# A change to a kernel

A Trainium2 kernel in raw Bass. Each change is traced through the code before it is run; then its result is given, and at the end why.

## The inputs

From the reference program:

~~~python
kernel_name = 'mk_pixart_seq_d1_seqx_r2_222b25'
~~~

The reference program's inputs, by name, type and shape:

~~~text
x: float32 [16, 256, 512]
cond_1024: float32 [16, 512]
ctx_1024: float32 [16, 256, 512]
L0_xcond_ln1_w: float32 [1024, 512]
L0_xcond_ln1_b: float32 [1024]
L0_xcond_ln2_w: float32 [1024, 512]
L0_xcond_ln2_b: float32 [1024]
L0_xcond_ln3_w: float32 [1024, 512]
L0_xcond_ln3_b: float32 [1024]
L0_xcond_qkv_w: float32 [1536, 512]
L0_xcond_sa_out_w: float32 [512, 512]
L0_xcond_q_w: float32 [512, 512]
L0_xcond_k_w: float32 [512, 512]
L0_xcond_v_w: float32 [512, 512]
L0_xcond_ca_out_w: float32 [512, 512]
L0_xcond_ffn_w1: float32 [2048, 512]
L0_xcond_ffn_b1: float32 [2048]
L0_xcond_ffn_w2: float32 [512, 2048]
L0_xcond_ffn_b2: float32 [512]
~~~

## The kernel

This version passes the check below. Parts that the changes do not touch are left out, as marked.

~~~python
from contextlib import ExitStack
import concourse.bass as bass
import numpy as np
from concourse import mybir
F32 = mybir.dt.float32
F32R = mybir.dt.float32r
ACT = mybir.ActivationFunctionType
ALU = mybir.AluOpType
AX = mybir.AxisListType
P = 128
EPS = 1e-5
ROPE_BASE = 10000.0
MATS = "qkvo"
KC = 4
T = 2
LAG = 13
WARM_START, WARM_X = 14, 14
LOW = 5
EARLY = 8
BY_ACT = 2
NE = 3
def stage_order(B):
    N = 2 * B
    places = {}
    def put(place, *step):
        places.setdefault(place, []).append(step)
    def weight_rows(place, rows, gap, lead):
        for n, row in enumerate(rows):
            put(place + gap * n - lead, "w_load", *row)
            put(place + gap * n, "w_high", *row)
            put(place + gap * n + LOW, "w_low", *row)
    def layer_rows(layer, m):
        return [(layer, m, c) for c in range(KC)]
    def spread(first, count, units):
        last = {}
        for n, unit in enumerate(units):
            place = first + n * count // len(units)
            put(place, *unit)
            last[unit[:4]] = place
        return last
    def project(m, i, t):
        return [("project", m, i, t, c) for c in range(KC)]
    def turns(last):
        for step, place in last.items():
            put(place + 5, "rope_high", *step[1:])
            put(place + 7, "rope_low", *step[1:])
            put(place + 7, "spill", *step[1:])
    def shares(*stretches):
        last = {}
        for first, count, units in stretches:
            last.update(spread(first, count, units))
        return last
# ... lines 53 to 114 left out
        if i == N - 2:
            weight_rows(p + 2, [("ffn", k, 0) for k in (4, 0, 2, 5, 6, 7, 1, 3)], 6, 15)
    for G in range(2 * N):
        turn = 32 if G < 2 * B else 30
        for n, kind in ((24, "log"), (25, "max_split"), (turn, "max_turn"), (turn + 1, "max_copy"), (turn + 2, "max_rows")):
            put(24 * G + n, kind, G)
    for quad in range(2, 4 * N):
        put(12 * quad - 20, "stack", "k", quad)
        put(12 * quad - 17, "stack", "q", quad)
    for G in range(2 * N):
        place = 3 * (8 * G + LAG + 8) + 2
        for n, kind in enumerate(("mix", "o_split", "o_low")):
            put(place + n, kind, G)
    rows = {m: layer_rows(0, m) for m in MATS}
    yield ("warm", WARM_START)
    yield ("ones",)
    for h in range(2):
        yield ("mod_load", 0, h, None)
        if h == 0:
# ... lines 134 to 143 left out
    def split(m, cs):
        for c in cs:
            yield ("w_high", *rows[m][c])
            yield ("w_low", *rows[m][c])
    def rotated(m, t):
        for kind in ("rope_high", "rope_low", "spill"):
            yield (kind, m, 0, t)
# ... lines 151 to 168 left out
    yield from (step for step in early if step[0] == "stats")
    for c in range(KC - 1):
        yield ("w_high", *rows["v"][c])
    yield from project("k", 0, 0)
    yield from (step for step in early if step[0] == "norm")
    yield from rotated("k", 0)
    yield ("w_high", *rows["v"][KC - 1])
    yield from project("q", 0, 0)
    yield from (step for step in early if step[0] == "scale")
    yield from rotated("q", 0)
    yield ("stack", "k", 0)
    for c in range(2):
        yield ("w_low", *rows["v"][c])
    yield from project("k", 0, 1)
    yield ("stack", "q", 0)
    yield from rotated("k", 1)
    for c in range(2, KC):
        yield ("w_low", *rows["v"][c])
    x_turns = [step for step in early if step[0] in turns_of_x]
    yield from project("q", 0, 1)
# ... lines 189 to 197 left out
    HEADS = 16 * N
# ... lines 199 to 212 left out
def block_kernel(nc, x, condT, ctxT, lnT, lnb, attnT, w1T, b1, w2T, b2, cos, sin, pick, ident_in, x1, x2, out):
    B, L, D = x.shape
    H = 2 * pick.shape[1]
    HD = D // H
    HALF = HD // 2
    F = b1.shape[1] * P
    HG = H // 2
    FC = F // P
    ROWS = 3 * HD
    OH = 4
    MROWS = ROWS + 2
    N_ITEMS = 2 * B
    order = list(stage_order(B))
    kinds = {}
    nth = {}
    for step in order:
        kinds[step[0]] = kinds.get(step[0], 0) + 1
        nth[step] = kinds[step[0]]
    products, raw_turn = {}, {}
    for step in order:
# ... lines 233 to 244 left out
    NW = 4
    slot_loads, turn = [0] * NW, 0
    for step in order:
# ... lines 248 to 257 left out
    for step in order:
        if step in raw_turn:
# ... lines 260 to 263 left out
    for step in order:
# ... lines 265 to 269 left out
    NB = 3
    score_users = [step for step in order if step[0] in ("scores", "weigh", "max_turn", "mix")]
    score_turn = {step: n for n, step in enumerate(score_users)}
    NS = 5
    with ExitStack() as whole:
        turned = {m: nc.dram_tensor(f"{m}_turned", (2, D, 2, L), F32, kind="Internal").ap() for m in "qk"}
        def sem(name):
            return whole.enter_context(nc.semaphore(name))
        def keep(name, shape, dt=F32):
            return whole.enter_context(nc.sbuf_tensor(name, shape, dt))
        ident = keep("ident", [P, P])
# ... lines 281 to 288 left out
        def early_hidden(c):
            return v_kept[c // 2][:, c % 2, :]
        def hidden_row(k):
            c = k // 2
            if k % 2 == 0:
                return w1T[:, c * P:(c + 1) * P].rearrange("(k p) f -> p k f", p=P)
            return w2T[c * P:(c + 1) * P, :]
        def hidden_view(k, raw):
            return raw.rearrange("p (k f) -> p k f", k=KC) if k % 2 == 0 else raw
        w_split = sem("w_split")
        with ExitStack() as stage:
            def sb(name, shape, dt=F32):
                return stage.enter_context(nc.sbuf_tensor(name, shape, dt))
# ... lines 302 to 315 left out
            NT = 2
            rot_hi, rot_lo = (sb(f"rot_{part}", [P, NT, 2, L], F32R) for part in ("hi", "lo"))
            NQ = 6
            qT = sb("qT", [MROWS, NQ, OH, L], F32R)
            kT = sb("kT", [MROWS, NQ, OH, L], F32R)
            NV = 3
            v_sb = [sb(f"v_sb{n}", [P, T, D]) if n == (N_ITEMS - 1) % NV else v_kept[(N_ITEMS - 2 - n) % NV == 0] for n in range(NV)]
            neg_max = [sb(f"neg_max{n}", [P, T, HG]) for n in range(2)]
            total = [sb(f"total{n}", [P, T, HG]) for n in range(2)]
            log_sb = sb("log_sb", [P, T, HG])
            shift = sb("shift", [P, T, HG])
            max_parts = sb("max_parts", [P, T, ROWS])
            max_rows = [sb(f"max_rows{n}", [2 * HG, L], F32R) for n in range(2)]
            NP = 9
            prob = sb("prob", [P, NP, T, L])
            o_hi = sb("o_hi", [P, KC, L], F32R)
            o_lo = sb("o_lo", [P, KC, L], F32R)
            def psum(name, n):
                return stage.enter_context(nc.psum_tensor(name, [P, n, 512], F32))
# ... lines 335 to 339 left out
            first_q = [v_sb[1 + c // 2][:, c % 2, :] for c in range(KC)]
            first_q_in = [sem(f"first_q_in{c}") for c in range(KC)]
            mod_parts = [prob_row[:, 2 * KC * D:(2 * KC + 1) * D], w_raw[:, 0, :], w_raw[:, 0, :]]
            small_in = {name: sem(f"{name}_in") for name in ("cond", "lnb", "ident", "cos", "sin")}
            x_in, res_in, ctx_in = (sem(n) for n in ("x_in", "res_in", "ctx_in"))
            raw_in = [sem(f"raw_in{n}") for n in range(NW)]
            spilled = {m: [sem(f"spilled_{m}{t}") for t in range(T)] for m in "qk"}
            stack_in = {m: [sem(f"stack_{m}{n}") for n in range(4)] for m in "qk"}
            max_rows_in = [sem(f"max_rows_in{n}") for n in range(2)]
            STACKS = {"q": 2, "k": 3}
            mod_done, mod_turned, x_turned, product_done, scores_done, max_turned, weigh_done, mix_done, rows_used = (
                sem(n) for n in ("mod_done", "mod_turned", "x_turned", "product_done", "scores_done",
                                 "max_turned", "weigh_done", "mix_done", "rows_used"))
            mod_copied = sem("mod_copied")
            w_hi_done, x_full, x_hi_done, ctx_hi_done, rot_hi_done, v_done, maxes_copied, exp_done, total_done, log_done, o_hi_done = (
                sem(n) for n in ("w_hi_done", "x_full", "x_hi_done", "ctx_hi_done", "rot_hi_done", "v_done",
                                 "maxes_copied", "exp_done", "total_done", "log_done", "o_hi_done"))
            parts_cleared = sem("parts_cleared")
            cond_padded = sem("cond_padded")
            early_done, early_kept = sem("early_done"), sem("early_kept")
            constants_set, ones_set, mod_summed, mod_added, norm_stats, norm_means, norm_var, x_normed, x_low_done, ctx_low_done = (
                sem(n) for n in ("constants_set", "ones_set", "mod_summed", "mod_added", "norm_stats", "norm_means", "norm_var",
                                 "x_normed", "x_low_done", "ctx_low_done"))
            cos_done, rope_taken, max_done, shift_done, max_hi_done, max_split, o_lo_done, res_added = (
                sem(n) for n in ("cos_done", "rope_taken", "max_done", "shift_done", "max_hi_done",
                                 "max_split", "o_lo_done", "res_added"))
            rstd_done, rope_added, rot_lo_done = (sem(n) for n in ("rstd_done", "rope_added", "rot_lo_done"))
            def by_halves(w, row, m):
                if m not in ("q", "k"):
                    return w[:, row, :]
                return w[:, row, :].rearrange("p (s h d) -> p h s d", s=2, d=HALF)
            def bank(step):
                return bank_turn[step] % NB
            def bank_left(step):
                n = bank_turn[step] - NB
                if n < 0:
                    return None
                old = bank_users[n]
                if old[0] == "project":
                    m, i, t = old[1:4]
                    if m == "v":
                        return v_done, values[i, t]
                    if m == "o":
                        return res_added, sums[i, t]
                    return rope_taken, ropes[m, i, t]
                if old[0] == "turn_x":
                    return x_full, nth[old]
                if old[0] == "mod":
                    return mod_copied, nth[old]
                if old[0] == "early":
                    return early_kept, nth[old]
                return mod_summed, nth[old]
            def score_bank(step):
                return score_turn[step] % NS
            def scores_left(step):
                n = score_turn[step] - NS
                if n < 0:
                    return None
                old = score_users[n]
                return {"scores": total_done, "weigh": exp_done, "max_turn": maxes_copied, "mix": o_lo_done}[old[0]], nth[old]
            def sides(m, i):
                if m == "o":
                    return o_hi, o_lo
                if i < B and i % 2 == 0 or B <= i < N_ITEMS and m in "kv" or i == N_ITEMS + 1:
                    return ctx_hi, ctx_lo
                return x_hi, x_lo
            def x_users(i):
                before = i - 2 if i < B or i > N_ITEMS else i - 1
                readers = "qkv" if before < B else "q" if i <= N_ITEMS else "kv"
                return max(products[m, before, t] for m in readers for t in range(T))
            def raw_row(layer, m, c):
                if (layer, m) == (0, "q"):
                    return first_q[c], first_q_in[c], 16
                slot, loads = raw_turn["w_load", layer, m, c]
                return w_raw[:, slot, :], raw_in[slot], 16 * loads
            def raw_left(step):
                old = raw_before[step]
                if old is None:
                    return None
                if old[0] == "w_load":
                    return w_split, nth["w_low", *old[1:]]
                return mod_turned, nth["mod_turn", *old[1:3]]
            def x_ready(m, i, c):
                if m == "o":
                    return o_lo_done, 2 * i + c // 2 + 1
                half = c // 2
                if m in "kv" and i >= B:
                    return ctx_low_done, 2 * (i - B) + half + 1
                return x_low_done, nth["x_low", i, half]
            def last_use(m, layer, c):
                return nth["project", m, layer * B + B - 1, 1, c]
            def rot_free(n):
                m, i, t = list(ropes)[n - 1 - NT]
                return spilled[m][t], 32 * (i + 1)
            def attention_tensor(eng):
                for step in order:
                    kind = step[0]
                    if step in bank_turn:
                        if left := bank_left(step):
                            eng.wait_ge(*left)
                    if step in score_turn:
                        if left := scores_left(step):
                            eng.wait_ge(*left)
                    if kind == "warm":
                        eng.wait_ge(parts_cleared, 1)
                        for _ in range(step[1]):
                            eng.matmul(ps_s[0:ROWS, 0, 0:ROWS], max_parts[:, 0, 0:ROWS], max_parts[:, 1, 0:ROWS], start=True, stop=True)
                    elif kind == "mod":
                        n, h = step[1:]
                        if n == 0 and h == 0:
                            eng.wait_ge(small_in["cond"], 16)
                            eng.wait_ge(cond_padded, 1)
                        for c in range(KC):
                            if n:
                                slot, loads = raw_turn["mod_load", n, h, c]
                                eng.wait_ge(raw_in[slot], 16 * loads)
                                row = w_raw[:, slot, :]
                            else:
# ... lines 458 to 516 left out
                    elif kind == "max_turn":
                        G = step[1]
                        eng.wait_ge(max_split, G + 1)
                        for t in range(T):
                            ins = eng.transpose(ps_s[0:2 * HG, score_bank(step), t * P:(t + 1) * P],
                                                max_parts[:, t, 0:2 * HG], ident[:, :])
                        ins.then_inc(max_turned, 1)
                    elif kind == "weigh":
                        n = step[1]
                        quad, j = divmod(n, OH)
                        if n % HG == 0:
                            G = n // HG
                            eng.wait_ge(max_rows_in[G % 2], 16 * (G // 2 + 1))
                        if n == 0:
                            eng.wait_ge(ones_set, 1)
                        for t in range(T):
                            ins = eng.matmul(ps_s[:, score_bank(step), t * L:(t + 1) * L], kT[:, quad % NQ, j, t * P:(t + 1) * P],
                                             qT[:, quad % NQ, j, :], start=True, stop=True)
                        ins.then_inc(weigh_done, 1)
                    elif kind == "mix":
                        G = step[1]
                        i, g = divmod(G, 2)
                        b = score_bank(step)
                        if g == 0:
                            eng.wait_ge(v_done, values[i, 1])
                        for c in (2 * g, 2 * g + 1):
                            eng.wait_ge(exp_done, OH * (KC * i + c + 1))
                            cols = slice((c % 2) * L, (c % 2 + 1) * L)
                            for k in range(T):
# ... lines 546 to 548 left out
                                                     v_sb[i % NV][:, k, c * P + j * HD:c * P + (j + 1) * HD],
                                                     prob[:, n % NP, k, :], start=k == 0, stop=k == T - 1)
                            ins.then_inc(mix_done, 1)
            def attention_scalar(eng):
                eng.preload_act_table_set("natural_log_exp_and_others")
                eng.dma_start(ident[:, :], ident_in).then_inc(small_in["ident"], 16)
                eng.dma_start(ln_b[:, :, :], lnb).then_inc(small_in["lnb"], 16)
                for step in order:
                    kind = step[0]
                    if kind == "w_high":
# ... lines 559 to 568 left out
                        if layer == "ffn":
                            eng.wait_ge(product_done, products[MATS[m // KC], 2 * B - 1, 1])
                        eng.activation(by_halves(w_hi, row, m), raw, ACT.Copy).then_inc(w_hi_done, 1)
                    elif kind == "mod_copy":
                        n, h = step[1:]
                        eng.wait_ge(mod_done, nth[step])
                        if h:
                            eng.wait_ge(mod_turned, nth[step] - 1)
                        eng.activation(mod_parts[n], ps_g[:, bank(("mod", n, h)), :], ACT.Copy).then_inc(mod_copied, 1)
                        if n == 0 and h == 0:
                            eng.dma_start(cos_sb[:, :], cos).then_inc(small_in["cos"], 16)
# ... lines 580 to 595 left out
                    elif kind == "x_high":
                        i, half = step[1:]
                        eng.wait_ge(x_full, nth[step])
                        if i >= 2 and half == 0:
                            eng.wait_ge(product_done, x_users(i))
                        ks = slice(2 * half, 2 * half + 2)
                        eng.activation(sides("q", i)[0][:, ks, :], xT[:, ks, :], ACT.Copy).then_inc(x_hi_done, 1)
                    elif kind == "ctx_split":
                        i = step[1]
# ... lines 605 to 607 left out
                        for half in range(2):
                            ks = slice(2 * half, 2 * half + 2)
                            eng.activation(ctx_hi[:, ks, :], xT[:, ks, :], ACT.Copy).then_inc(ctx_hi_done, 1)
                    elif kind == "rope_high":
                        n = ropes[step[1:]]
                        eng.wait_ge(rope_added, n)
                        if n > NT:
                            eng.wait_ge(*rot_free(n))
                        eng.activation(rot_hi[:, n % NT, :, :], rope_c[n % 2][:, :, :], ACT.Copy).then_inc(rot_hi_done, 1)
                    elif kind == "max_copy":
                        G = step[1]
                        eng.wait_ge(max_turned, G + 1)
                        if G >= 2:
                            eng.wait_ge(max_rows_in[G % 2], 16 * (G // 2))
                        eng.activation(max_rows[G % 2][:, :], ps_s[0:2 * HG, score_bank(("max_turn", G)), 0:L],
                                       ACT.Copy).then_inc(maxes_copied, 1)
                    elif kind == "max_rows":
                        G = step[1]
                        eng.wait_ge(maxes_copied, G + 1)
                        if G >= NQ // 2:
                            eng.wait_ge(weigh_done, HG * (G - NQ // 2 + 1))
                        first = 2 * G % NQ
                        into = qT[ROWS:MROWS, first:first + 2, :, :]
                        eng.dma_start(into.rearrange("p g h l -> p (g h) l").bitcast(F32),
                                      max_rows[G % 2][:, :].bitcast(F32)).then_inc(max_rows_in[G % 2], 16)
                    elif kind == "total":
                        n = step[1]
                        G, j = divmod(n, HG)
                        eng.wait_ge(max_done, n + 1)
                        if j == 0 and G >= 2:
                            eng.wait_ge(log_done, G - 1)
                        scores = ps_s[:, score_bank(("scores", n)), :]
                        for t in range(T):
                            ins = eng.activation(scores[:, t * L:(t + 1) * L], scores[:, t * L:(t + 1) * L], ACT.Exp,
                                                 bias=neg_max[G % 2][:, t, j:j + 1], accum_out=total[G % 2][:, t, j:j + 1])
                        ins.then_inc(total_done, 1)
                    elif kind == "log":
                        G = step[1]
                        eng.wait_ge(total_done, HG * (G + 1))
                        if G:
                            eng.wait_ge(shift_done, G)
                        eng.activation(log_sb[:, :, :], total[G % 2][:, :, :], ACT.Ln).then_inc(log_done, 1)
                    elif kind == "weigh":
                        n = step[1]
                        eng.wait_ge(weigh_done, n + 1)
                        if n >= NP:
                            eng.wait_ge(mix_done, (n - NP) // OH + 1)
                        eng.activation(prob[:, n % NP, :, :].rearrange("p t l -> p (t l)"), ps_s[:, score_bank(step), :],
                                       ACT.Exp).then_inc(exp_done, 1)
                    elif kind == "o_split":
                        G = step[1]
# ... lines 659 to 662 left out
                        eng.activation(o_hi[:, 2 * g:2 * g + 2, :], ps_s[:, score_bank(("mix", G)), :].rearrange("p (c l) -> p c l", l=L),
                                       ACT.Copy).then_inc(o_hi_done, 1)
                eng.preload_act_table_set("gelu_and_others")
            def attention_vector(eng):
                eng.memset(max_parts[:, :, 0:ROWS], 0.0).then_inc(parts_cleared, 1)
                eng.memset(neg_half[:, :], -0.5).then_inc(constants_set, 1)
                eng.memset(cond_sb[:, KC * B:(KC + 1) * B], 0.0).then_inc(cond_padded, 1)
                for step in order:
                    kind = step[0]
                    if kind == "stats":
                        i, t = step[1:]
                        eng.wait_ge(x_in, 16 * (i + 1))
                        if i:
                            eng.wait_ge(norm_means, T * i)
                        eng.bn_stats(stats[:, t, :], xn[:, t, :]).then_inc(norm_stats, 1)
                    elif kind == "norm":
                        i = step[1]
                        eng.wait_ge(norm_stats, T * (i + 1))
                        if i:
                            eng.wait_ge(x_normed, T * i)
                        for t in range(T):
                            eng.bn_aggr(mv[:, t, :], stats[:, t, :]).then_inc(norm_means, 1)
                        eng.wait_ge(norm_means, T * (i + 1))
                        if i:
                            eng.wait_ge(rstd_done, i)
                        eng.tensor_scalar(rstd_in[:, :], mv[:, :, 1], EPS, None, ALU.add).then_inc(norm_var, 1)
                    elif kind == "scale":
                        i, t = step[1:]
                        eng.wait_ge(rstd_done, i + 1)
                        eng.tensor_scalar(xn[:, t, :], xn[:, t, :], mv[:, t, 0:1], rstd[:, t:t + 1],
                                          ALU.subtract, ALU.mult).then_inc(x_normed, 1)
                    elif kind == "mod_add":
                        n, h = step[1:]
                        if n == 0 and h == 0:
                            eng.wait_ge(small_in["lnb"], 16)
                        eng.wait_ge(mod_turned, nth[step])
                        mine = gb[:, n, h * KC:(h + 1) * KC, :]
                        of_chunk = ps_g[:, bank(("mod_turn", n, h)), :].rearrange("p (k c b) -> p k b c", c=KC, b=2 * B)
                        before = ln_b[:, n, h * KC:(h + 1) * KC].unsqueeze(2).broadcast_to([P, KC, B])
                        eng.tensor_reduce(mine, of_chunk[:, :, 0:B, :], AX.X, ALU.add).then_inc(mod_summed, 1)
                        eng.wait_ge(mod_summed, nth[step])
                        if h == 0:
                            eng.scalar_tensor_tensor(mine, mine, 1.0, before, ALU.add, ALU.add).then_inc(mod_added, 1)
                        else:
                            eng.tensor_tensor(mine, mine, before, ALU.add).then_inc(mod_added, 1)
                    elif kind == "w_low":
                        layer, m, c = step[1:]
                        raw = raw_row(layer, m, c)[0]
                        row = m if layer == "ffn" else MATS.index(m) * KC + c
                        eng.wait_ge(w_hi_done, nth["w_high", layer, m, c])
                        eng.tensor_tensor(by_halves(w_lo, row, m), raw, by_halves(w_hi, row, m).bitcast(F32),
                                          ALU.subtract).then_inc(w_split, 1)
                    elif kind == "ones":
                        eng.memset(kT[ROWS:MROWS, :, :, :].bitcast(F32), 1.0).then_inc(ones_set, 1)
                    elif kind == "project" and step[1] in "qk" and step[4] == KC - 1:
                        m, i, t = step[1:4]
                        n = ropes[m, i, t]
                        b = bank(("project", m, i, t, 0))
                        if n == 1:
                            eng.wait_ge(small_in["cos"], 16)
                            eng.wait_ge(small_in["sin"], 16)
                        eng.wait_ge(product_done, products[m, i, t])
                        if n > 2:
# ... lines 726 to 750 left out
                    elif kind == "scores":
# ... lines 752 to 754 left out
                        if j == 0 and G >= 2:
                            eng.wait_ge(max_split, G - 1)
                        eng.tensor_reduce(neg_max[G % 2][:, :, j], ps_s[:, score_bank(step), :].rearrange("p (t l) -> p t l", l=L),
                                          AX.X, ALU.max, negate=True).then_inc(max_done, 1)
                    elif kind == "max_split":
                        G = step[1]
                        eng.wait_ge(max_done, HG * (G + 1))
                        if G:
                            eng.wait_ge(max_turned, G)
                        eng.wait_ge(log_done, G + 1)
                        eng.tensor_tensor(shift[:, :, :], neg_max[G % 2][:, :, :], log_sb[:, :, :], ALU.subtract).then_inc(shift_done, 1)
                        eng.wait_ge(shift_done, G + 1)
                        eng.tensor_reduce(max_parts[:, :, 0:HG].bitcast(F32R), shift[:, :, :].unsqueeze(3), AX.X,
                                          ALU.max).then_inc(max_hi_done, 1)
                        eng.wait_ge(max_hi_done, G + 1)
                        eng.tensor_tensor(max_parts[:, :, HG:2 * HG], shift[:, :, :], max_parts[:, :, 0:HG],
                                          ALU.subtract).then_inc(max_split, 1)
                    elif kind == "o_low":
                        G = step[1]
                        eng.wait_ge(o_hi_done, G + 1)
                        chunks = slice(2 * (G % 2), 2 * (G % 2) + 2)
                        eng.tensor_tensor(o_lo[:, chunks, :], ps_s[:, score_bank(("mix", G)), :].rearrange("p (c l) -> p c l", l=L),
                                          o_hi[:, chunks, :].bitcast(F32), ALU.subtract).then_inc(o_lo_done, 1)
                    elif kind == "x_low" and step[1] == 1:
                        i, half = step[1:]
                        ks = slice(2 * half, 2 * half + 2)
                        eng.wait_ge(x_hi_done, nth["turn_x", i, half])
                        hi, lo = sides("q", i)
                        eng.tensor_tensor(lo[:, ks, :], xT[:, ks, :], hi[:, ks, :].bitcast(F32), ALU.subtract).then_inc(x_low_done, 1)
                    elif kind == "turn_x" and step[1] >= BY_ACT:
                        i, half = step[1:]
                        layer, b = divmod(i, B)
                        if half == 0:
                            eng.wait_ge(mod_added, nth["mod_add", layer, 1])
                            if i < B or i >= N_ITEMS:
                                eng.wait_ge(x_low_done, nth["x_low", i - 1, 1])
                            else:
                                eng.wait_ge(ctx_low_done, 2 * (i - B + 1))
# ... lines 793 to 835 left out
                def load_x(i):
                    layer, b = divmod(i, B)
                    if i:
                        eng.wait_ge(x_turned, nth["turn_x", i - 1, 1])
                    if layer:
                        eng.wait_ge(x_out, 16 * (i - B + 1))
                    eng.dma_start(xn[:, :, :], (x, x1, x2)[layer][b].rearrange("(t p) d -> p t d", p=P)).then_inc(x_in, 16)
# ... lines 843 to 926 left out
        with ExitStack() as stage:
            def sb(name, shape, dt=F32):
                return stage.enter_context(nc.sbuf_tensor(name, shape, dt))
            U = 4 * P
            UT = U // P
            NU = B * L // U
            PER = U // L
            PAIRS = FC // 2
            W_PLACE = {1: 0, 2: 1, 4: 2, 5: 3, 6: 4, 7: 5, 3: 6}
            X_PLACE = {n: n - 1 for n in range(1, 8)}
            PRODUCTS = ((1, 2, 5, 6), (7,), (4, 3))
            BANK = {5: 1, 3: 1, 2: 2}
            OPENS = (1, 5, 2)
            X_ORDER = (1, 2, 3, 7, 5, 6, 4)
            NX = len(X_ORDER)
            WF = 2 * P
            cw_hi, cw_lo = ([sb(f"cw_{part}{n}", [P, 7 * WF], F32R) for n in range(2)] for part in ("hi", "lo"))
            s_sb = sb("s_sb", [P, 4, WF])
            NR = 4
# ... lines 946 to 956 left out
            def factors(part, kept):
                return [[kept[:, n // 2, 2 * (n % 2):2 * (n % 2) + 2, :] if s == 0 and n < 4 else sb(f"xf_{part}{s}{n}", [P, 2, L], F32R)
                         for n in range(7)] for s in range(2)]
            xf_hi, xf_lo = factors("hi", xx_hi), factors("lo", xx_lo)
            NH = 3
# ... lines 962 to 965 left out
            ps_y = stage.enter_context(nc.psum_tensor("ps_y", [P, UT, 512], F32))
            ps_h = stage.enter_context(nc.psum_tensor("ps_h", [P, 4, 512], F32))
# ... lines 968 to 977 left out
            def down_row(c):
                return 2 * c + 1 if 2 * c + 1 < EARLY else c + EARLY // 2 if c + EARLY // 2 < 4 * KC else 2 * (c + EARLY // 2 - 4 * KC)
            def up_place(c):
                n = c - EARLY // 2
                return divmod(n, 3) if n < 6 else (1, n - 6) if n < 9 else (0, n - 9)
            def up_row(c):
                if 2 * c < EARLY:
                    return w_hi[:, 2 * c, :], w_lo[:, 2 * c, :]
                buffer, n = up_place(c)
                cols = slice(n * D, (n + 1) * D)
                return cw_hi[buffer][:, cols], cw_lo[buffer][:, cols]
            def row_of(k):
                if k % 2 == 0:
                    return up_row(k // 2)
                return w_hi[:, down_row(k // 2), :], w_lo[:, down_row(k // 2), :]
            def factor_buffer(p):
                return (p + 1) % 2
            def pair_raw(p, n):
                return 2 * FC - EARLY + 2 * p + n
            def hidden_order():
                ahead = EARLY
                def next_x(u, first):
                    if u == NU:
                        return []
                    halves = [(j, half) for j in range(PER) for half in range(2)]
                    steps = [(place, ("norm", u, j)) for j, place in enumerate((2, 6))]
                    steps += [(place, ("scale", u, j)) for j, place in enumerate((3, 7))]
                    steps += [(place, ("turn", u, *jh)) for jh, place in zip(halves, (4, 5, 8, 9))]
                    steps += [(place, ("factor_low", u, n)) for n, place in enumerate((8, 9, 11, 12, 13, 14, 15))]
                    steps += [(place, ("factor", u, n)) for n, place in enumerate((6, 7, 10, 11, 12, 13, 14))]
                    if first == 0:
                        steps = [(place + (place < 10) - (step[0].startswith("factor") and step[2] == NX - 1), step) for place, step in steps]
                    return steps
# ... lines 1011 to 1048 left out
            def bank(p, n):
                return BANK[n] if n in BANK else 3 * (p % 2)
            def ups(p, n):
                return FC - NE + 7 * p + n
            def chunk_up(c):
                return c - NE + 1
            def gelus(a):
                if a < FC:
                    return a + 1
                p, n = divmod(a - FC, 2)
                return FC + 3 * p + 2 + n
            def downs(a):
                u, c = divmod(a, FC)
                if c == FC - 1:
                    return y_done, UT * (u + 1)
                return down_done, a + 1 - u
            def turned(u, j, half):
                return 2 * (PER * (u - 1) + j) + half + 1
# ... lines 1067 to 1144 left out
            def weights_free(p):
                return ups(p - 2, 7) if p >= 2 else chunk_up(FC - 1) if p else chunk_up(FC - 4)
            def split_free(k):
                if k % 2 == 0:
                    c = k // 2
                    return max((chunk_up(old) for old in range(EARLY // 2, c) if up_place(old) == up_place(c)), default=0)
                row = down_row(k // 2)
                return chunk_up(row // 2) if NE <= row // 2 < EARLY // 2 else 0
            def hidden_scalar(eng):
                def round_hidden(a):
                    if a >= NH:
                        eng.wait_ge(*downs(a - NH))
                    eng.activation(h_hi[a % NH][:, :], h_sb[a % 2][:, :], ACT.Copy).then_inc(h_hi_done, 1)
                def copy_sum(p, n):
                    eng.wait_ge(up_done, ups(p, (1, 4, 5)[n]))
                    eng.activation(u_sb[n][:, :], ps_h[:, bank(p, 1), 0:L], ACT.Copy).then_inc(u_copied, 1)
                def second_chunk(p):
                    a = FC + 2 * p + 1
                    c = a % FC
                    eng.wait_ge(c_done, 3 * p + 3)
                    eng.activation(h_sb[1][:, :], h_sb[1][:, :], ACT.Gelu, bias=b1_sb[:, c:c + 1]).then_inc(gelu_done, 1)
                    eng.wait_ge(gelu_done, gelus(a))
                    round_hidden(a)
# ... lines 1168 to 1239 left out
            def factor_of(n):
                return (xb[0][0], xb[0][1], xb[1][1], t_sb, xb[1][0], t_sb, xb[0][1])[n]
            def factor_ready(u, n):
                if n < 3:
                    return fx_full, turned(u, *((0, 0), (0, 1), (1, 1))[n])
                return t_done, 4 * (u - 1) + n - 2
            def hidden_vector(eng):
                eng.memset(half_sb[:, :], -0.5).then_inc(half_set, 1)
                def rest_of_hidden(a):
                    eng.wait_ge(h_hi_done, a + 1)
                    eng.tensor_tensor(h_lo[a % NH][:, :], h_sb[a % 2][:, :], h_hi[a % NH][:, :].bitcast(F32),
                                      ALU.subtract).then_inc(h_lo_done, 1)
# ... lines 1252 to 1323 left out
                def residual(u, j):
                    eng.wait_ge(fres_in[j], 16 * (u + 1))
                    for t in range(j * T, (j + 1) * T):
                        eng.tensor_tensor(f_res[t], f_res[t], b2_sb[:, :], ALU.add).then_inc(b2_added, 1)
# ... lines 1328 to 1370 left out
                def load_residual(u):
                    if u in (0, NU - 1):
                        eng.wait_ge(x_out, 16 * N_ITEMS)
                    for j in range(PER):
                        into = res if j == 0 else f_more
                        if u == 0 and j:
                            eng.wait_ge(gelu_done, NE)
                        eng.dma_start(into[:, :, :], x2[u * PER + j].rearrange("(t p) d -> p t d", p=P)).then_inc(fres_in[j], 16)
                def load_x(u, j):
                    n = PER * (u - 1) + j
                    if n:
                        eng.wait_ge(fx_turned, 2 * n)
                    else:
                        eng.wait_ge(gelu_done, 2)
                    if u == NU - 1:
                        eng.wait_ge(x_out, 16 * N_ITEMS)
                    eng.dma_start(xn[:, :, :], x2[u * PER + j].rearrange("(t p) d -> p t d", p=P)).then_inc(fx_in, 16)
                def load_row(n):
                    k = n + EARLY if n < 2 * FC - EARLY else 2 * ((n - (2 * FC - EARLY)) % FC ^ 1)
                    if n >= NR:
                        old = n - NR
                        if old < 2 * FC - EARLY:
                            eng.wait_ge(f_split, old + 1)
                        else:
                            eng.wait_ge(cw_lo_done, 3 * ((old - (2 * FC - EARLY)) // 2 + 1))
                    eng.dma_start(hidden_view(k, raw[n % NR][:, :]), hidden_row(k)).then_inc(fraw_in[n % NR], 16)
# ... lines 1397 to 1434 left out
def rope_tables(length, half):
    inv_freq = (1.0 / np.float32(ROPE_BASE) ** (np.arange(half, dtype=np.float32) / np.float32(half))).astype(np.float32)
    ang = np.arange(length, dtype=np.float32)[None, :] * np.tile(inv_freq, P // half)[:, None]
    by = (2 * half) ** -0.25
    return (np.cos(ang) * by).astype(np.float32), (np.sin(ang) * by).astype(np.float32)
def kernel(x, cond_1024, ctx_1024, L0_xcond_ln1_w, L0_xcond_ln1_b, L0_xcond_ln2_w, L0_xcond_ln2_b,
# ... lines 1441 to 1445 left out
    B, L, D = a["x"].shape
    half = 16
    cos, sin = rope_tables(L, half)
# ... lines 1449 to 1453 left out
    arrays = {
# ... lines 1455 to 1466 left out
        "pick": np.tile(np.eye(D // (2 * half) // 2, dtype=np.float32), (2, 1)),
# ... lines 1468 to 1471 left out
    ins = [nc.dram_tensor(f"in_{n}", v.shape, mybir.dt.from_np(v.dtype), kind="ExternalInput").ap() for n, v in arrays.items()]
    x1, x2 = (nc.dram_tensor(n, (B, L, D), F32, kind="Internal").ap() for n in ("x_after_self", "x_after_cross"))
    out = nc.dram_tensor("out_y", (B, L, D), F32, kind="ExternalOutput").ap()
# ... lines 1475 to 1478 left out
~~~

## The check

Each version is built for the chip and then run in the instruction-level simulator with its race detector on. The run must end, and the outputs must be finite and agree with the reference within bounds. A version can fail by a data race, a semaphore race, a deadlock, NaN or inf, wrong values, a read of memory that it has not written, or a refusal by the build. The simulator fills memory that was never written with NaN and refuses most reads of bytes that still belong to an earlier tile.

## Change 1, to the kernel above

~~~diff
--- before.py
+++ after.py
@@ -115,8 +115,7 @@
         if i == N - 2:
             weight_rows(p + 2, [("ffn", k, 0) for k in (4, 0, 2, 5, 6, 7, 1, 3)], 6, 15)
     for G in range(2 * N):
-        turn = 32 if G < 2 * B else 30
-        for n, kind in ((24, "log"), (25, "max_split"), (turn, "max_turn"), (turn + 1, "max_copy"), (turn + 2, "max_rows")):
+        for n, kind in ((24, "log"), (25, "max_split"), (32, "max_turn"), (33, "max_copy"), (35, "max_again")):
             put(24 * G + n, kind, G)
     for quad in range(2, 4 * N):
         put(12 * quad - 20, "stack", "k", quad)
@@ -127,7 +126,6 @@
             put(place + n, kind, G)
     rows = {m: layer_rows(0, m) for m in MATS}
     yield ("warm", WARM_START)
-    yield ("ones",)
     for h in range(2):
         yield ("mod_load", 0, h, None)
         if h == 0:
@@ -172,16 +170,22 @@
     yield from project("k", 0, 0)
     yield from (step for step in early if step[0] == "norm")
     yield from rotated("k", 0)
+    for slot in range(2):
+        yield ("select", slot)
     yield ("w_high", *rows["v"][KC - 1])
     yield from project("q", 0, 0)
     yield from (step for step in early if step[0] == "scale")
     yield from rotated("q", 0)
+    for slot in range(2, 4):
+        yield ("select", slot)
     yield ("stack", "k", 0)
     for c in range(2):
         yield ("w_low", *rows["v"][c])
     yield from project("k", 0, 1)
     yield ("stack", "q", 0)
     yield from rotated("k", 1)
+    for slot in range(4, 6):
+        yield ("select", slot)
     for c in range(2, KC):
         yield ("w_low", *rows["v"][c])
     x_turns = [step for step in early if step[0] in turns_of_x]
@@ -220,7 +224,7 @@
     FC = F // P
     ROWS = 3 * HD
     OH = 4
-    MROWS = ROWS + 2
+    MROWS = ROWS + 2 * HG
     N_ITEMS = 2 * B
     order = list(stage_order(B))
     kinds = {}
@@ -324,8 +328,8 @@
             total = [sb(f"total{n}", [P, T, HG]) for n in range(2)]
             log_sb = sb("log_sb", [P, T, HG])
             shift = sb("shift", [P, T, HG])
-            max_parts = sb("max_parts", [P, T, ROWS])
-            max_rows = [sb(f"max_rows{n}", [2 * HG, L], F32R) for n in range(2)]
+            max_parts = sb("max_parts", [P, T, MROWS])
+            select = sb("select", [P, HG])
             NP = 9
             prob = sb("prob", [P, NP, T, L])
             o_hi = sb("o_hi", [P, KC, L], F32R)
@@ -340,25 +344,25 @@
             first_q = [v_sb[1 + c // 2][:, c % 2, :] for c in range(KC)]
             first_q_in = [sem(f"first_q_in{c}") for c in range(KC)]
             mod_parts = [prob_row[:, 2 * KC * D:(2 * KC + 1) * D], w_raw[:, 0, :], w_raw[:, 0, :]]
-            small_in = {name: sem(f"{name}_in") for name in ("cond", "lnb", "ident", "cos", "sin")}
+            small_in = {name: sem(f"{name}_in") for name in ("cond", "lnb", "ident", "cos", "sin", "select")}
             x_in, res_in, ctx_in = (sem(n) for n in ("x_in", "res_in", "ctx_in"))
             raw_in = [sem(f"raw_in{n}") for n in range(NW)]
             spilled = {m: [sem(f"spilled_{m}{t}") for t in range(T)] for m in "qk"}
             stack_in = {m: [sem(f"stack_{m}{n}") for n in range(4)] for m in "qk"}
-            max_rows_in = [sem(f"max_rows_in{n}") for n in range(2)]
+            rows_placed, rows_again = sem("rows_placed"), sem("rows_again")
             STACKS = {"q": 2, "k": 3}
             mod_done, mod_turned, x_turned, product_done, scores_done, max_turned, weigh_done, mix_done, rows_used = (
                 sem(n) for n in ("mod_done", "mod_turned", "x_turned", "product_done", "scores_done",
                                  "max_turned", "weigh_done", "mix_done", "rows_used"))
             mod_copied = sem("mod_copied")
-            w_hi_done, x_full, x_hi_done, ctx_hi_done, rot_hi_done, v_done, maxes_copied, exp_done, total_done, log_done, o_hi_done = (
+            w_hi_done, x_full, x_hi_done, ctx_hi_done, rot_hi_done, v_done, exp_done, total_done, log_done, o_hi_done = (
                 sem(n) for n in ("w_hi_done", "x_full", "x_hi_done", "ctx_hi_done", "rot_hi_done", "v_done",
-                                 "maxes_copied", "exp_done", "total_done", "log_done", "o_hi_done"))
+                                 "exp_done", "total_done", "log_done", "o_hi_done"))
             parts_cleared = sem("parts_cleared")
             cond_padded = sem("cond_padded")
             early_done, early_kept = sem("early_done"), sem("early_kept")
-            constants_set, ones_set, mod_summed, mod_added, norm_stats, norm_means, norm_var, x_normed, x_low_done, ctx_low_done = (
-                sem(n) for n in ("constants_set", "ones_set", "mod_summed", "mod_added", "norm_stats", "norm_means", "norm_var",
+            constants_set, select_set, mod_summed, mod_added, norm_stats, norm_means, norm_var, x_normed, x_low_done, ctx_low_done = (
+                sem(n) for n in ("constants_set", "select_set", "mod_summed", "mod_added", "norm_stats", "norm_means", "norm_var",
                                  "x_normed", "x_low_done", "ctx_low_done"))
             cos_done, rope_taken, max_done, shift_done, max_hi_done, max_split, o_lo_done, res_added = (
                 sem(n) for n in ("cos_done", "rope_taken", "max_done", "shift_done", "max_hi_done",
@@ -396,7 +400,7 @@
                 if n < 0:
                     return None
                 old = score_users[n]
-                return {"scores": total_done, "weigh": exp_done, "max_turn": maxes_copied, "mix": o_lo_done}[old[0]], nth[old]
+                return {"scores": total_done, "weigh": exp_done, "max_turn": rows_placed, "mix": o_lo_done}[old[0]], nth[old]
             def sides(m, i):
                 if m == "o":
                     return o_hi, o_lo
@@ -518,17 +522,19 @@
                         G = step[1]
                         eng.wait_ge(max_split, G + 1)
                         for t in range(T):
-                            ins = eng.transpose(ps_s[0:2 * HG, score_bank(step), t * P:(t + 1) * P],
-                                                max_parts[:, t, 0:2 * HG], ident[:, :])
+                            ins = eng.transpose(ps_s[0:MROWS, score_bank(step), t * P:(t + 1) * P],
+                                                max_parts[:, t, :], ident[:, :])
                         ins.then_inc(max_turned, 1)
                     elif kind == "weigh":
                         n = step[1]
                         quad, j = divmod(n, OH)
                         if n % HG == 0:
                             G = n // HG
-                            eng.wait_ge(max_rows_in[G % 2], 16 * (G // 2 + 1))
+                            eng.wait_ge(rows_placed, G + 1)
+                        elif n % HG == OH:
+                            eng.wait_ge(rows_again, n // HG + 1)
                         if n == 0:
-                            eng.wait_ge(ones_set, 1)
+                            eng.wait_ge(select_set, NQ)
                         for t in range(T):
                             ins = eng.matmul(ps_s[:, score_bank(step), t * L:(t + 1) * L], kT[:, quad % NQ, j, t * P:(t + 1) * P],
                                              qT[:, quad % NQ, j, :], start=True, stop=True)
@@ -552,6 +558,7 @@
             def attention_scalar(eng):
                 eng.preload_act_table_set("natural_log_exp_and_others")
                 eng.dma_start(ident[:, :], ident_in).then_inc(small_in["ident"], 16)
+                eng.dma_start(select[ROWS:MROWS, :], pick).then_inc(small_in["select"], 16)
                 eng.dma_start(ln_b[:, :, :], lnb).then_inc(small_in["lnb"], 16)
                 for step in order:
                     kind = step[0]
@@ -617,19 +624,18 @@
                     elif kind == "max_copy":
                         G = step[1]
                         eng.wait_ge(max_turned, G + 1)
-                        if G >= 2:
-                            eng.wait_ge(max_rows_in[G % 2], 16 * (G // 2))
-                        eng.activation(max_rows[G % 2][:, :], ps_s[0:2 * HG, score_bank(("max_turn", G)), 0:L],
-                                       ACT.Copy).then_inc(maxes_copied, 1)
-                    elif kind == "max_rows":
-                        G = step[1]
-                        eng.wait_ge(maxes_copied, G + 1)
                         if G >= NQ // 2:
                             eng.wait_ge(weigh_done, HG * (G - NQ // 2 + 1))
-                        first = 2 * G % NQ
-                        into = qT[ROWS:MROWS, first:first + 2, :, :]
-                        eng.dma_start(into.rearrange("p g h l -> p (g h) l").bitcast(F32),
-                                      max_rows[G % 2][:, :].bitcast(F32)).then_inc(max_rows_in[G % 2], 16)
+                        eng.activation(qT[ROWS:MROWS, 2 * G % NQ, :, :],
+                                       ps_s[ROWS:MROWS, score_bank(("max_turn", G)), 0:L].unsqueeze(1).broadcast_to([2 * HG, OH, L]),
+                                       ACT.Copy).then_inc(rows_placed, 1)
+                    elif kind == "select":
+                        slot = step[1]
+                        if slot == 0:
+                            eng.wait_ge(small_in["select"], 16)
+                        first = slot % 2 * OH
+                        eng.activation(kT[ROWS:MROWS, slot, :, :], select[ROWS:MROWS, first:first + OH].unsqueeze(2).broadcast_to([2 * HG, OH, L]),
+                                       ACT.Copy).then_inc(select_set, 1)
                     elif kind == "total":
                         n = step[1]
                         G, j = divmod(n, HG)
@@ -664,7 +670,7 @@
                                        ACT.Copy).then_inc(o_hi_done, 1)
                 eng.preload_act_table_set("gelu_and_others")
             def attention_vector(eng):
-                eng.memset(max_parts[:, :, 0:ROWS], 0.0).then_inc(parts_cleared, 1)
+                eng.memset(max_parts[:, :, :], 0.0).then_inc(parts_cleared, 1)
                 eng.memset(neg_half[:, :], -0.5).then_inc(constants_set, 1)
                 eng.memset(cond_sb[:, KC * B:(KC + 1) * B], 0.0).then_inc(cond_padded, 1)
                 for step in order:
@@ -712,8 +718,10 @@
                         eng.wait_ge(w_hi_done, nth["w_high", layer, m, c])
                         eng.tensor_tensor(by_halves(w_lo, row, m), raw, by_halves(w_hi, row, m).bitcast(F32),
                                           ALU.subtract).then_inc(w_split, 1)
-                    elif kind == "ones":
-                        eng.memset(kT[ROWS:MROWS, :, :, :].bitcast(F32), 1.0).then_inc(ones_set, 1)
+                    elif kind == "max_again":
+                        G = step[1]
+                        eng.wait_ge(rows_placed, G + 1)
+                        eng.tensor_copy(qT[ROWS:MROWS, (2 * G + 1) % NQ, :, :], qT[ROWS:MROWS, 2 * G % NQ, :, :].bitcast(F32)).then_inc(rows_again, 1)
                     elif kind == "project" and step[1] in "qk" and step[4] == KC - 1:
                         m, i, t = step[1:4]
                         n = ropes[m, i, t]
@@ -764,10 +772,10 @@
                         eng.wait_ge(log_done, G + 1)
                         eng.tensor_tensor(shift[:, :, :], neg_max[G % 2][:, :, :], log_sb[:, :, :], ALU.subtract).then_inc(shift_done, 1)
                         eng.wait_ge(shift_done, G + 1)
-                        eng.tensor_reduce(max_parts[:, :, 0:HG].bitcast(F32R), shift[:, :, :].unsqueeze(3), AX.X,
+                        eng.tensor_reduce(max_parts[:, :, ROWS:ROWS + HG].bitcast(F32R), shift[:, :, :].unsqueeze(3), AX.X,
                                           ALU.max).then_inc(max_hi_done, 1)
                         eng.wait_ge(max_hi_done, G + 1)
-                        eng.tensor_tensor(max_parts[:, :, HG:2 * HG], shift[:, :, :], max_parts[:, :, 0:HG],
+                        eng.tensor_tensor(max_parts[:, :, ROWS + HG:MROWS], shift[:, :, :], max_parts[:, :, ROWS:ROWS + HG],
                                           ALU.subtract).then_inc(max_split, 1)
                     elif kind == "o_low":
                         G = step[1]
~~~

### Trace

**Step 1. Hunks in order.**
- Schedule: `max_turn` at 24G+32 for every G, `max_copy` at 33, and `max_again` at 35 in place of `max_rows`. `("ones",)` goes, and `("select", 0..5)` enter in pairs.
- `MROWS`: ROWS+2 becomes ROWS+2*HG, which sizes qT and kT.
- `max_parts` widens to MROWS, `select` is added, and the two `max_rows` go.
- Semaphores: `rows_placed`, `rows_again`, `select_set` and `select_in` arrive; `max_rows_in` (two), `maxes_copied` and `ones_set` go.
- `scores_left`: a `max_turn` bank is released by `rows_placed`.
- Tensor: the transpose output covers 0:MROWS, and `weigh` has new waits.
- Scalar: a DMA of `pick`; `max_copy` writes qT directly; `select` writes kT.
- Vector: a wider memset, `max_again`, and shifted columns in `max_split`.

**Step 2. Shapes.** half=16 gives HD=32. The printed views with KC=4 and P=128 give D=512, so `pick` is tile(eye(8),(2,1)), shape [16, 8]. H=16, HG=8, ROWS=96, MROWS=112. T*P gives L=256. The DMA `select[ROWS:MROWS, :]` is [16, 8], equal to `pick`. The old row count 98 was one hi row and one lo row; the new 112 is eight hi and eight lo. Contraction over 112 partitions is below 128.

**Step 3. Space.** Two `max_rows` free 2*256*4 = 2048 bytes per partition. `max_parts` adds 2*16*4 = 128 and `select` adds 32. qT and kT change only in partitions, so the total falls. Semaphores: four out, four in.

**Step 4. Is the algebra the same?** Row 96+r of kT at slot s, head j holds pick[r, (s%2)*4+j], which is 1 when r%8 = (s%2)*4+j. NQ=6 is even, so quad%6 has the parity of quad. Head n=8G+5 has quad 2G+1, j=1, first=4, so column 5 and rows 101 and 109 are selected. The transpose puts `max_parts` column 96+5 (hi) in row 101 and column 104+5 (lo) in row 109. `neg_max[..., j]` is indexed by the same head in the group, so hi+lo of head 5 is added. The other rows contribute 0 times a finite value. The last slot, 5, also has first=4. The values match the former ones-row scheme.

**Step 5. Are all bytes read by the transpose written?** It reads `max_parts[:, t, :]`, columns 0..111. The memset now covers every column; `max_split` rewrites 96..103 and 104..111. Columns 0..95 stay zero, and `eng.wait_ge(parts_cleared, 1)` at `warm` orders the memset before tensor reads. The warm matmul reads only 0:96, which is never rewritten. Overwriting by group G+1 is held by `eng.wait_ge(max_turned, G)` in the `max_split` form; for G=1 that is transpose 0 complete. The low subtraction reads 96:104 after `max_hi_done`. No gap here.

**Step 6. Operand rules.** The transpose takes [128,112] against ident [128,128] and writes [112,128] fp32 at columns t*128 of one bank; two together occupy 1024 bytes. The activation reads `ps_s[96:112, bank, 0:256]` broadcast to [16,4,256] and writes `qT[96:112, slot, :, :]`, [16,4,256]. Input and output both start at partition 96. ScalarE may read PSUM, as the Trainium skill's PSUM page lists. `select` broadcasts [16,4] to [16,4,256], with output of equal shape. The vector copy has one SBUF input and a disjoint output slot, so the overlap warning for 2-port mode does not apply. Outputs are F32R, so the matmul operands are produced in that type.

**Step 7. Slot reuse by `max_copy`.** Slots are 2G%6: G=0→0, 1→2, 2→4, 3→0. At G=3 the wait is `weigh_done` ≥ 8*(3-3+1)=8: all eight weighs of group 0 are complete, and these read slots 0 and 1. A middle group, G=5, writes slot 4 after weigh_done ≥ 24, which covers group 2. The last G=2N-1 uses the same formula. Stack DMAs into rows 0:96 touch other partitions; their waits are left out, but the row split is unchanged.

**Step 8. Can `max_again` race?** It writes slot (2G+1)%6 after `rows_placed` ≥ G+1. For G=3 it writes slot 1. The prior readers are weighs 4..7 of group 0, complete before the scalar engine issued max_copy 3, whose completion raises `rows_placed`. Does the next max_copy into its source slot wait for its read? Max_copy 3 needs weigh_done 8; weigh 4 first waited `rows_again` ≥ 1, set by the completed copy 0. That chain closes the write-after-read, although no scalar wait names `rows_again`.

**Step 9. Reads by `weigh`.** n=0 waits `rows_placed` 1 and `select_set` 6; n=4 waits `rows_again` 1; n=8 waits `rows_placed` 2; n=12 waits `rows_again` 2. Weighs 5..7 follow on the same queue. All six selects increment `select_set` once each, and the first waits `small_in["select"]` at 16, the full count of its single DMA. Each new semaphore has one producing queue and is only compared upward, so no foreign increment can satisfy a wait.

**Step 10. PSUM bank release.** Group G's `max_turn` has nth G+1, and `rows_placed` reaches G+1 after max_copy G has read the bank. The fifth next user waits for that. `max_again` reads SBUF, so it needs no bank. The larger transpose output stays in the bank already reserved by `scores_left`.

**Step 11. Could the order deadlock?** Mix G sits at 24G+65, three places per head with LAG 13; this suggests weighs from about 24G+39, though those puts are left out. Max_copy at 24G+33 and max_again at 24G+35 precede that. Max_copy waits on weighs of group G-3, far earlier. Vector reaches max_again after split G at 24G+25. `max_split` G+1 at 24G+49 waits for transpose G+1, meaning the one of group G at 24G+32. Moving later groups from 30 to 32 reuses the spacing of the earlier groups. Removed `ones_set` loses its printed waiter; removed `max_rows_in` and `maxes_copied` lose their printed waits too. Uses in left-out lines cannot be read.

**Step 12. Early aliasing.** Selects write kT rows 96:112 of all six slots, and those rows first serve weigh 0. The printed early views use v_sb, prob_row and w_raw, none of which is kT. The definitions at 335-339 are left out.

**Step 13. Forecast.** No fault was found. The riskiest new access is `max_again` across slots 2G and 2G+1; `weigh_done` at max_copy together with `elif n % HG == OH: eng.wait_ge(rows_again, ...)` closes it on both sides. The version should pass, with residual doubt from the left-out lines.

Verdict before the run: it passes the check (chance of passing: 88 in 100).

### Result

The version passed the check. It also gave the right result on a Trainium2 chip.

## Why change 1 passed

A near version failed with a data race:

~~~text
PsumBankConflict: PSUM bank conflict (core 0): Activation READ(ps_s) and the earlier DVE READ(ps_s) both use PSUM bank 1, partitions 96-127, and nothing orders them: the earlier instruction is DVE instruction #80 and engine Activation is only synchronized with DVE instructions through #78.
Prior Instruction I-17208 : DVE TensorCopy wait:S[max_turned]>=1 out=[dt.float32r@qT_set+590848:[[6144, 16], [1, 1024]]] in=[dt.float32@ps_s_set+246272:[[2560, 16], [0, 4], [1, 256]]]  update:S[rows_placed_by_vector]++1
[cut]
~~~

From that version to this one (the hunks that bear on the fault; 5 others are left out):

~~~diff
--- before.py
+++ after.py
@@ -556,14 +556,4 @@
                                                      prob[:, n % NP, k, :], start=k == 0, stop=k == T - 1)
                             ins.then_inc(mix_done, 1)
-            def place_rows(eng, G, n):
-                eng.wait_ge(max_turned, G + 1)
-                if G >= NQ // 2:
-                    eng.wait_ge(weigh_done, HG * (G - NQ // 2 + 1))
-                into = qT[ROWS:MROWS, (2 * G + n) % NQ, :, :]
-                rows = ps_s[ROWS:MROWS, score_bank(("max_turn", G)), 0:L].unsqueeze(1).broadcast_to([2 * HG, OH, L])
-                if n == 0:
-                    eng.activation(into, rows, ACT.Copy).then_inc(rows_placed[0], 1)
-                else:
-                    eng.tensor_copy(into, rows).then_inc(rows_placed[1], 1)
             def attention_scalar(eng):
                 eng.preload_act_table_set("natural_log_exp_and_others")
@@ -634,5 +624,10 @@
                     elif kind == "max_copy":
                         G = step[1]
-                        place_rows(eng, G, 0)
+                        eng.wait_ge(max_turned, G + 1)
+                        if G >= NQ // 2:
+                            eng.wait_ge(weigh_done, HG * (G - NQ // 2 + 1))
+                        eng.activation(qT[ROWS:MROWS, 2 * G % NQ, :, :],
+                                       ps_s[ROWS:MROWS, score_bank(("max_turn", G)), 0:L].unsqueeze(1).broadcast_to([2 * HG, OH, L]),
+                                       ACT.Copy).then_inc(rows_placed, 1)
                     elif kind == "select":
                         slot = step[1]
@@ -724,6 +719,8 @@
                         eng.tensor_tensor(by_halves(w_lo, row, m), raw, by_halves(w_hi, row, m).bitcast(F32),
                                           ALU.subtract).then_inc(w_split, 1)
-                    elif kind == "max_copy":
-                        place_rows(eng, step[1], 1)
+                    elif kind == "max_again":
+                        G = step[1]
+                        eng.wait_ge(rows_placed, G + 1)
+                        eng.tensor_copy(qT[ROWS:MROWS, (2 * G + 1) % NQ, :, :], qT[ROWS:MROWS, 2 * G % NQ, :, :].bitcast(F32)).then_inc(rows_again, 1)
                     elif kind == "project" and step[1] in "qk" and step[4] == KC - 1:
                         m, i, t = step[1:4]
~~~

The weakest place is copying one transposed block of maxima into two qT slots. Scalar's `max_copy` is the only reader of `ps_s[ROWS:MROWS, score_bank(("max_turn", G)), 0:L]` for this. Vector's `max_again` first runs `eng.wait_ge(rows_placed, G + 1)`, then reads `qT[ROWS:MROWS, 2 * G % NQ, :, :]` in SBUF. That wait orders the SBUF read after the write, and no second engine reads the PSUM block.

In the near version, `place_rows` ran on both engines. Each waited for `max_turned` and, from G=3, `weigh_done`, but neither waited for the other. The message names DVE #80, a TensorCopy updating `rows_placed_by_vector`, against an Activation read of bank 1, partitions 96-127, with Activation synchronized only through #78. The activation instruction is cut off; it is likely the n == 0 branch for the same G.

The deciding rule is in the message and in the Trainium skill's PSUM page: two engines may not touch one bank and quadrant together, reads against reads included. The page reports wrong data and status 1004 on trn2; no run of the near version on a chip is shown. Releasing the bank on `rows_placed` alone is enough, since Vector no longer reads it. Weighs of the odd slot wait for `rows_again`.

The trace in hindsight. The forecast was right. Step 10 decided it: max_copy reads the bank, and "`max_again` reads SBUF, so it needs no bank". Steps 8 and 9 closed the slot hand-over. The trace did not name the two-engine bank conflict as the hazard avoided. Recounted: MROWS 96+16=112; four semaphores out and four in; G=3 waits for 8 weighs and G=5 for 24; two [16, 256] fp32 buffers free 2048 bytes per partition. Step 11's weigh place 24G+39 was a guess, and steps 11 and 12 rested partly on left-out lines. The pass settles in the simulator the doubts over leftover uses of removed semaphores and early aliasing; the right result on the chip was measured separately.

To carry over. When a change makes Vector fill a second buffer from a PSUM block that Scalar also evacuates, check that something orders the two engines on that bank and quadrant even if both only read, or that the second copy reads the first SBUF result after waiting for its completion.
